# A change to a kernel

A Trainium2 kernel in raw Bass. Each change is traced through the code before it is run; then its result is given, and at the end why.

## The inputs

From the reference program:

~~~python
kernel_name = 'mk_gnn_resnorm_d2_gnn_r8_2f79fb'
~~~

The reference program's inputs, by name, type and shape:

~~~text
x: float32 [6250, 96]
src: int32 [106250]
dst: int32 [106250]
edge_attr_96: float32 [106250, 96]
L0_gnn_W_pre: float32 [96, 96]
L0_gnn_b_pre: float32 [96]
L0_gnn_W1: float32 [96, 96]
L0_gnn_b1: float32 [96]
L0_gnn_W2: float32 [96, 96]
L0_gnn_b2: float32 [96]
L1_gnn_W_lin: float32 [96, 96]
L1_gnn_b_lin: float32 [96]
L1_gnn_W_root: float32 [96, 96]
L1_gnn_b_root: float32 [96]
~~~

## The kernel

This version passes the check below. Parts that the changes do not touch are left out, as marked.

~~~python
from contextlib import ExitStack
import concourse.bass as bass
from concourse import mybir
F32 = mybir.dt.float32
BF16 = mybir.dt.bfloat16
I32 = mybir.dt.int32
ALU = mybir.AluOpType
ACT = mybir.ActivationFunctionType
AX = mybir.AxisListType
P = 128
N_NODES, D = 6250, 96
N_EDGES = 106250
EPS = 1e-5
UT = 5
GU = 3
BODY_TILES = N_EDGES // P
REM = N_EDGES - BODY_TILES * P
UNITS = BODY_TILES // UT
TAILS = [P] * (BODY_TILES - UNITS * UT) + [REM]
ALL_UNITS = UNITS + 1
COLS = BODY_TILES + 1
WIDE = 22
GROUPS = WIDE + UNITS - WIDE * GU
GT = GU * UT
WIDE_COLS = WIDE * GT
LAST_COL = (UNITS - 1) * UT
WIN = 128
NARROW = 64
WINDOWS = -(-N_NODES // WIN)
GS, ES, MS = 8, 4, 5
EARLY = 5
EARLY_TILES = EARLY * UT
ROWS_AT = 12
CT = 4
CN = CT * P
NT = -(-N_NODES // P)
NP = NT * P
REST = N_NODES - (NT - 1) * P
WHOLE = tuple(range(0, NT, CT)) + (NT,)
FINE = (0,) + tuple(range(3, NT - 5, CT)) + (NT - 4, NT - 2, NT)
CHUNKS = len(WHOLE) - 1
CUTS = len(FINE) - 1
BATCHES = -(-EARLY_TILES // CT)
XT_AT = (0, 1, 4, 8, CHUNKS)
PHASES = (16, 8)
RATE, RATE_LAST = 1.25, (1.5, 2, 3, 3, 5, 8)
TWO_FROM = 8
LATER = 2
AHEAD = 108
ZS = 5
BY_VECTOR = 2
REUSED = 3
WD = 5
NW = N_NODES // WD
PAIRS = NW // 2
PK = -(-PAIRS // P)
WK = 2 * PK
KC = NT * WD
BP = 4
BUILDS = -(-PAIRS // BP)
GW = 25
GD = GW * WD
STORES = N_NODES // GD
DN = 2 * GD
SPANS = N_NODES // DN
PS = 8
SPLIT = 12
UPPER = N_NODES - SPLIT * DN
FLAG_AT = 1
BUILD_AT = 3
BUILD_STEP = 0.65
CREDIT = (11.0, 14.0)
LEAST = ((124, 8), (ALL_UNITS - 12, 4), (ALL_UNITS, 2))
SETS = (0, 5, 10, 15, 20, 25, 30, 35, 40, 45, 48, 50)
FINALS = len(SETS) - 1
ROWS = (slice(0, GD // 16 * 16), slice(GD // 16 * 16, GD))
EAGER = 5
EAGER_SPANS = SETS[EAGER] // 2
LOADED = (0, 1, 2, 3, 7, 4, 5, 6)
LOAD_AT, LOAD_STEP = 116, 4
assert REM > 0 and UT * D <= 512 and EARLY <= GS and NW * WD == N_NODES
assert NT % CT == 1 and len(TAILS) == 1 and SETS[-1] == STORES and STORES % 2 == 0 and STORES * GD == N_NODES
assert UNITS % 2 == 0
assert CUTS - 1 == next(c for c in range(CUTS) if FINE[c] == NT - 2) and FINE[CUTS - 2] == NT - 4
def needed(c):
    part = min(FINE[c + 1] * P, N_NODES) / N_NODES
    edges = N_EDGES * part + 4.4 * (N_EDGES * part * (1 - part)) ** 0.5 + 20
    units = min(-(-int(edges) // (P * UT)), UNITS)
    return GROUPS if c == CUTS - 1 else group_of(units - 1) + 1
def group_of(u):
    return min(u // GU if u < WIDE * GU else WIDE + u - WIDE * GU, GROUPS - 1)
def by_bank(u):
    return u % 2 == 0 and u < AHEAD
def reach(g):
    return WIN if g < WIDE else NARROW
def first_unit(g):
    return g * GU if g < WIDE else WIDE * GU + g - WIDE
def last_unit(g):
    return UNITS if g == GROUPS - 1 else first_unit(g + 1) - 1
def sizes(u):
    return [P] * UT if u < UNITS else TAILS
def tiles_of_cut(c):
    return FINE[c + 1] - FINE[c]
def last_pair_of(k):
    return (k * GW + GW - 1) // 2
def span_end(e):
    return DN * e + DN
def span_chunk(e):
    return next(c for c in range(CUTS) if FINE[c + 1] * P >= span_end(e))
def phases_of(c):
    return [p for p in range(PHASES[0]) if c < TWO_FROM or p not in (3, 14, 15)]
def schedule():
    order, pieces, runs = [], [], []
    added = [min(last_unit(g) + LATER, ALL_UNITS) for g in range(GROUPS)]
    steps = {u: [] for u in range(ALL_UNITS)}
    at = 0
# ... lines 117 to 127 left out
    def upto(e):
        return min(known, CUTS - 2 if e < EAGER_SPANS else CUTS - 1)
    def begin(e):
        to = upto(e)
        is_apart = span_chunk(e) >= known
        takes = None if is_apart else apart[e]
        apart[e] = len(runs) if is_apart else None
        runs.append([e, None, is_apart, takes])
        return [(e, c, len(runs) - 1, c == summed[e], c == to - 1) for c in range(summed[e], to)]
    def emit_piece(u):
        e, c, r, first, last = open_run.pop(0)
        order.append(("piece", len(pieces)))
        pieces.append((e, c, r, first, last))
        runs[r][1] = len(pieces) - 1
        summed[e] = c + 1
        if last:
            waiting.append((u, r))
    def pick(u, least):
        best, most = None, least - 1
        for e in range(SPANS):
            ready = span_chunk(e) < known or e >= SPLIT
            if ready and stored[2 * e + 1] + 4 <= u:
                gain = FINE[upto(e)] - FINE[summed[e]]
                if gain > most:
                    best, most = e, gain
        return best
    def flush(u):
        while waiting and waiting[0][0] < u:
            order.append(("dense", waiting.pop(0)[1]))
    def next_piece(u, least):
        if not open_run:
            e = pick(u, least)
            if e is not None:
                while len(waiting) > 2:
                    order.append(("dense", waiting.pop(0)[1]))
                open_run.extend(begin(e))
        if open_run:
            emit_piece(min(u, UNITS))
    order += [("meta", 0), ("edges", 0)]
    for u in range(ALL_UNITS):
        if u < AHEAD:
            order += [("add", g) for g in range(WIDE, GROUPS) if added[g] == u]
            order.append(("unit", u))
        else:
            order.append(("sums", u))
        if u >= ALL_UNITS - GS:
            order.append(("back", u - (ALL_UNITS - GS)))
        if u == FLAG_AT:
            order.append(("flag", 0))
# ... lines 177 to 188 left out
        for i in range(slots):
# ... lines 190 to 196 left out
            if AHEAD <= u + 1 < ALL_UNITS:
                if i == 2:
                    order += [("add", g) for g in range(WIDE, GROUPS) if added[g] == u + 1]
                elif i == 3:
                    order.append(("hot", u + 1))
                elif i == 5:
                    order.append(("product", u + 1))
            if i < len(pairs):
                order.append(("pair", pairs[i]))
                for k in range(STORES):
                    if last_pair_of(k) == pairs[i]:
                        stored[k] = u + 1
            if credit >= CT:
                was = len(pieces)
                if open_run or not (waiting and u <= built + 1):
                    next_piece(u, next(n for until, n in LEAST if u < until))
                if len(pieces) > was:
                    credit -= tiles_of_cut(pieces[-1][1])
                else:
                    credit = min(credit, 2.0 * CT)
    order += [("add", g) for g in range(GROUPS) if added[g] == ALL_UNITS]
    order += [("load", c) for c in range(FINALS) if c not in LOADED]
    while open_run or pick(2 * ALL_UNITS, 1) is not None:
        next_piece(2 * ALL_UNITS, 1)
    flush(2 * ALL_UNITS)
    def step1(c, *ps):
        order.extend(("step1", p, c) for p in ps)
    behind = {0: ((0, 0), (0, 1)), 1: ((0, 2),), 5: ((0, 3), (0, 4), (1, 0), (1, 1)), 12: ((1, 2),)}
    for p in phases_of(CUTS - 1):
        order.append(("step0", p, CUTS - 1))
        order.extend(("step1",) + step for step in behind.get(p, ()))
    done = [x[2] for x in order if x[0:2] == ("step1", 1)]
    for c in range(FINALS + 2):
        if c < FINALS:
            if c >= EAGER:
                step1(c, 0)
            elif c not in done:
                step1(c, 1)
            step1(c, 2, 3)
        if 1 <= c <= FINALS:
            step1(c - 1, 4, 5)
        if c >= 2:
            step1(c - 2, 6, 7)
    return order, pieces, runs, apart
def build(nc, x, xT_in, src, dst, first, tile_first, tile_rows, edge, edge_tail, W_pre, b_pre, W1, b1, W2, b2,
          WlinT, b_lin, WrootT, b_root, out):
    with ExitStack() as ctx:
        def sb(name, shape, dt=F32):
            return ctx.enter_context(nc.sbuf_tensor(name, shape, dt))
        def sem(name):
            return ctx.enter_context(nc.semaphore(name))
        def sems(name):
            return [sem(name + "_r0"), sem(name + "_r1")]
        table = [nc.dram_tensor("table_h", (NP, D), F32).ap(),
                 nc.dram_tensor("table_t", (NP, D), F32).ap()]
        x2_hbm = nc.dram_tensor("x2_hbm", (NP, D), F32).ap()
        counts_hbm = nc.dram_tensor("counts_hbm", (STORES, P, NT * GD), BF16).ap()
# ... lines 254 to 266 left out
        def hot_b(j):
            return hots[:, j % 2, 0:BP * P * 2].rearrange("p (i b w) -> p i b w", i=BP, w=2)
        def hot_k(j):
            return hots[:, j % 2, BP * P * 2:].rearrange("p (i k w) -> p i k w", i=BP, w=2)
        def scratch(raw, q, dt=F32):
            return raw[:, q * WK * P:(q + 1) * WK * P].bitcast(dt).rearrange("p (k e) -> p k e", e=P)
# ... lines 273 to 281 left out
        dsts = sb("dsts", [P, COLS], I32)
        base = sb("base", [P, GROUPS], I32)
        rel = sb("rel", [P, COLS])
        taken = sb("taken", [P, GROUPS])
        ident = sb("ident", [P, P])
        iota = sb("iota", [P, 256])
# ... lines 288 to 296 left out
        w_root = sb("w_root", [D + 1, D])
        gath = sb("gath", [P, GS * UT, D])
        edg = sb("edg", [P, ES, UT, D])
        msg = sb("msg", [P, MS, UT, D + 1])
        onehot = sb("onehot", [P, MS, UT, WIN])
        rooms = {c: room for room, sets in ((counts_raw[:], (0, 1, 2, 3, 7)), (hots_raw[:], (4, 5, 6)),
# ... lines 303 to 306 left out
        for c in range(FINALS):
            tiles = 2 * tiles_of_cut(CUTS - 1) if c < EAGER else tiles_of_cut(CUTS - 1)
            words = (SETS[c + 1] - SETS[c]) * tiles * GD // 2
            at = taken_up.get(id(rooms[c]), 0)
            taken_up[id(rooms[c])] = at + words
# ... lines 312 to 338 left out
        def bank(name, shape):
            return ctx.enter_context(nc.psum_tensor(name, shape, F32))
# ... lines 341 to 387 left out
        s_xrows_kept = sem("s_xrows_kept")
        s_gath = [sem(f"s_gath{s}") for s in range(GS)]
        s_edge = [sem(f"s_edge{s}") for s in range(ES)]
        s_msg = sem("s_msg")
        s_eps = sem("s_eps")
        s_oh = sem("s_oh")
        s_seg = sem("s_seg")
        s_add = sem("s_add")
        s_cleared = sem("s_cleared")
# ... lines 397 to 404 left out
        s_lseg = sems("s_lseg")
        s_ladd = sems("s_ladd")
        s_xc = sem("s_xc")
        s_x1 = sem("s_x1")
        s_y1mm = sem("s_y1mm")
        s_x1n = sem("s_x1n")
        s_y1 = sem("s_y1")
        s_y2mm = sem("s_y2mm")
        s_y2 = sem("s_y2")
        s_zx = sem("s_zx")
        s_z = sem("s_z")
        s_x2 = sem("s_x2")
        s_x2t = sem("s_x2t")
        s_x2T = sem("s_x2T")
        s_tmm = sem("s_tmm")
        s_rmm = sem("s_rmm")
        s_t = sem("s_t")
        s_t1 = sem("s_t1")
        s_parts = sem("s_parts")
        s_xr = sem("s_xr")
        s_shipped = sem("s_shipped")
        s_back = [sem(f"s_back{s}") for s in range(GS)]
        s_aggn = sem("s_aggn")
        s_f = sem("s_f")
        s_shift = sem("s_shift")
        s_y = sem("s_y")
        s_y_rest = sem("s_y_rest")
        s_y_pool = sem("s_y_pool")
        s_out = [sem(f"s_out{s}") for s in range(ZS)]
        s_stat = sems("s_stat")
        s_mean = sems("s_mean")
        s_sum = sem("s_sum")
        s_mean_v = sem("s_mean_v")
        s_var = sems("s_var")
        s_sqrt = sems("s_sqrt")
        s_inv = sems("s_inv")
        order, pieces, runs, apart = schedule()
        def before(item, *of):
            return sum(1 for x in order[:order.index(item)] if x[0:len(of)] == of)
        def added_before(item):
            return before(item, "add")
        def sums_at(u):
            return order.index(("sums", u) if u >= AHEAD else ("unit", u))
        def rooted_before(item):
            return sum(1 for x in order[:order.index(item)] if x[0] == "step0" and x[1] == phases_of(x[2])[-1])
# ... lines 450 to 455 left out
        def bank_of(r):
            if r < one_bank:
                return 1
            return (r - one_bank) % 2 if r < two_banks else (r - two_banks) % 3
        def sums(r):
            return (bank_q[0], bank_q[1], edges_ps)[bank_of(r)]
        def run_before(r):
            return max((v for v in range(r) if bank_of(v) == bank_of(r)), default=None)
        def set_nodes(c):
            return slice(SETS[c] * GD, SETS[c + 1] * GD)
        def chunks_of(c):
            return sum(1 for f in range(CUTS) if FINE[f] * P < set_nodes(c).stop)
        def is_apart(k):
            return apart[k // 2] is not None
        def tiles_in(c, cuts=FINE):
            return cuts[c + 1] - cuts[c]
        def again_0(step):
            for c in range(CUTS):
                for p in phases_of(c):
                    step(p, CUTS + c, c)
        def again_1(step):
            for c in range(FINALS):
                for p in range(PHASES[1]):
                    step(p, FINALS + c, c)
        def out_before(n, c):
            each = 16 * len(ROWS)
            return each * (n // FINALS * len(range(c % ZS, FINALS, ZS)) + c // ZS)
        def back_count(n, c):
            return 16 * (n // FINALS * len(range(c % GS, FINALS, GS)) + c // GS + 1)
        def x_count(n):
            return 32 * (n + 1) + 16 * ((n + 1) // CUTS)
        def nodes_of(c, cuts=FINE):
            return slice(cuts[c] * P, cuts[c + 1] * P)
        def tiles_of(c, cuts=FINE):
            return slice(cuts[c], cuts[c + 1])
        def flat(a):
            return a.rearrange("p t d -> p (t d)")
        def rows_of(tab, c, cuts=FINE):
            return tab[nodes_of(c, cuts), :].rearrange("(t p) d -> p t d", p=P)
        def by_tile(bank, tiles, d=D):
            return bank[:, 0:tiles * d].rearrange("p (t d) -> p t d", d=d)
        def place_of(c):
            return (ALL_UNITS + c) % GS
        def back(c):
            return gath[0:GD, place_of(c) * UT:place_of(c) * UT + tiles_in(c, SETS)]
        def by_rows(tab, c):
            return tab[set_nodes(c), :].rearrange("(t p) d -> p t d", p=GD)
        def by_vector(c):
            return c >= FINALS - BY_VECTOR
        def of_its_kind(n, c):
            return n // FINALS * BY_VECTOR + c - (FINALS - BY_VECTOR) if by_vector(c) else \
                n // FINALS * (FINALS - BY_VECTOR) + c
        def set_bank(c):
            return (bank_q[0], bank_q[1], edges_ps, seg, seg_odd, bank_a, bank_b)[c % 7]
        def group_sum(g):
            return (seg, seg_odd)[g % 2][0:D + 1, 0:reach(g)]
        def turned_set(c):
            return set_bank(c)[0:GD, 0:tiles_in(c, SETS) * (D + 1)].rearrange("p (t d) -> p t d", d=D + 1)
        def per_node(v, tiles):
            return v.unsqueeze(2).to_broadcast([P, tiles, D])
        def gathers_before(u):
            return sum(16 * len(sizes(v)) for v in range(EARLY, u + 1) if v % GS == u % GS)
        def edges_landed(u):
            return sum(16 * (1 if v < UNITS else len(TAILS)) for v in range(u + 1) if v % ES == u % ES)
        def batch(b):
            return range(b * CT, min((b + 1) * CT, EARLY_TILES))
        def second_bank(c):
            return bank_b if c >= TWO_FROM else bank_a
        def pair_bank(m):
            return (bank_q[0], bank_b)[m % 2]
        def pairs_in(j):
            return min(BP, PAIRS - j * BP)
        def slot_tiles(u):
            s = u % GS
            return slice(s * UT, s * UT + len(sizes(u)))
        def left_flag(eng):
            eng.wait_ge(s_flag, 1)
            reg = eng.alloc_register("left_flag")
            eng.reg_load(reg, flag[0:1, 0:1])
            return reg
        block = ctx.enter_context(nc.Block())
        @block.sync
        def _(sp):
# ... lines 539 to 548 left out
            def load_edges(u):
                s = u % ES
                if u < UNITS:
                    sp.dma_start(edg[:, s].rearrange("p j d -> p (j d)"),
                                 edge[u * P:(u + 1) * P, :]).then_inc(s_edge[s], 16)
                else:
                    for j, k in enumerate(TAILS):
                        sp.dma_start(edg[0:k, s, j, :], edge_tail[j * P:j * P + k, :]
                                     ).then_inc(s_edge[s], 16)
            def load_x(n, c):
                if n > 0:
                    sp.wait_ge(s_zx, n)
                whole = tiles_in(c) - (c == CUTS - 1)
                sp.dma_start(xc[:, 0:whole], x[FINE[c] * P:(FINE[c] + whole) * P, :].rearrange("(t p) d -> p t d", p=P)
                             ).then_inc(s_xc, 16)
                cols = min(tiles_in(c) * P, N_NODES - FINE[c] * P)
                sp.dma_start(xTc[0:D, 0:cols], xT_in[:, FINE[c] * P:FINE[c] * P + cols]).then_inc(s_xc, 16)
                if c == CUTS - 1:
                    sp.dma_start(xc[0:REST, whole], x[N_NODES - REST:N_NODES, :]).then_inc(s_xc, 16)
            for u in range(ES):
                load_edges(u)
            for c in range(CHUNKS):
                sp.wait_ge(s_h, c + 1)
                sp.dma_start(rows_of(table[0], c, WHOLE),
                             h_out[:, c % 4, 0:tiles_in(c, WHOLE) * D].rearrange("p (t d) -> p t d", d=D)
                             ).then_inc(s_tab[c % 4], 16)
            for dst_tile, src_ap in ((w1[:], W1), (b1c[:], b1),
# ... lines 576 to 581 left out
            def store_counts(k):
                sp.wait_ge(s_kept, last_pair_of(k) + 1)
                sp.dma_start(counts_hbm[k], counts[:, k % 2].rearrange("p a n -> p (a n)")
                             ).then_inc(s_store[k % 2], 16)
            def load_piece(q):
                e, c = pieces[q][:2]
                for s in range(2):
                    sp.wait_ge(s_store[s], 16 * (e + 1))
                if q >= PS:
                    sp.wait_ge(s_used, q - PS + 1)
                cols = slice(FINE[c] * GD, FINE[c + 1] * GD)
                sp.dma_start(piece[:, q % PS, :, 0:tiles_in(c) * GD],
                             counts_hbm[2 * e:2 * e + 2, :, cols].rearrange("h b n -> b h n")
                             ).then_inc(s_piece[q % PS], 16)
            def load_last(c):
                if c in (0, 1, 2, 3, 7):
                    for s in range(2):
                        sp.wait_ge(s_store[s], 16 * len(range(s, STORES, 2)))
                elif c in (4, 5, 6):
                    sp.wait_ge(s_pair, PAIRS)
                    for s in range(2):
                        sp.wait_ge(s_store[s], 16 * len(range(s, STORES, 2)))
                else:
                    sp.wait_ge(s_msg, ALL_UNITS)
                cols = slice(FINE[CUTS - 2 if c < EAGER else CUTS - 1] * GD, NT * GD)
                sp.dma_start(last_counts[c].rearrange("p (h n) -> p h n", n=cols.stop - cols.start),
                             counts_hbm[SETS[c]:SETS[c + 1], :, cols].rearrange("h b n -> b h n")
                             ).then_inc(s_load[c], 16)
            def load_back(n, c):
                sp.wait_ge(s_xr, 16 * (n // FINALS * CUTS + chunks_of(c)))
                if c >= GS:
                    sp.wait_ge(s_out[c - GS], out_before(n, c - GS) + 16 * len(ROWS))
                elif n < FINALS:
                    sp.wait_ge(s_msg, ALL_UNITS - GS + c + 1)
                else:
                    sp.wait_ge(s_ladd[1], ALL_UNITS * WINDOWS + 1)
                sp.dma_start(back(c), by_rows(x2_hbm, c)).then_inc(s_back[c % GS], 16)
            def step_0(p, n, c):
                tiles = tiles_in(c)
                if p == 0 and n >= CUTS:
                    load_x(n, c)
                if p == 6 and n < CUTS - 1:
                    load_x(n + 1, c + 1)
                if p == 11:
                    sp.wait_ge(s_x2, n + 1)
                    sp.dma_start(rows_of(x2_hbm, c), xr[:, 0:tiles, 0:D]).then_inc(s_xr, 16)
                if p == 13 and n >= CUTS:
                    sp.wait_ge(s_t, n + 1)
                    sp.dma_start(rows_of(table[1], c), z[:, 1, 0:tiles]).then_inc(s_shipped, 16)
            def step_1(p, n, c):
                if p == 0 and n >= FINALS and c < GS:
                    load_back(n, c)
                if p == 7:
                    sp.wait_ge(s_y, n + 1)
                    if by_vector(c):
                        sp.wait_ge(s_y_rest, of_its_kind(n, c) + 1)
                    else:
                        sp.wait_ge(s_y_pool, of_its_kind(n, c) + 1)
                    rows = by_rows(out, c)
                    for part in ROWS:
                        sp.dma_start(rows[part], back(c)[part]).then_inc(s_out[c % ZS], 16)
                    if GS + c - REUSED < FINALS and c >= REUSED:
                        load_back(n + GS - REUSED, c + GS - REUSED)
            stores_sent, loaded, ahead = 0, 0, PS
            for item in order:
                what = item[0]
                if what in ("unit", "product"):
                    if item[1] + ES < ALL_UNITS:
                        sp.wait_ge(s_msg, item[1] + 1)
                        load_edges(item[1] + ES)
                elif what == "store":
                    store_counts(item[1])
                    stores_sent += 1
                elif what == "piece":
                    ahead = min(item[1] + PS, len(pieces))
                while loaded < ahead and 2 * pieces[loaded][0] + 2 <= stores_sent:
                    load_piece(loaded)
                    loaded += 1
                if what == "step0":
                    step_0(item[1], item[2], item[2])
                elif what == "load":
                    load_last(item[1])
                elif what == "back":
                    load_back(item[1], item[1])
                elif what == "step1":
                    step_1(item[1], item[2], item[2])
            flag_reg = left_flag(sp)
            with sp.If_ne(flag_reg, 0):
# ... lines 670 to 677 left out
                again_0(step_0)
                for s in range(ZS):
                    sp.wait_ge(s_out[s], out_before(FINALS, s))
                again_1(step_1)
                for s in range(ZS):
                    sp.wait_ge(s_out[s], out_before(2 * FINALS, s))
            for s in range(ZS):
                sp.wait_ge(s_out[s], out_before(FINALS, s))
        @block.gpsimd
        def _(pool):
# ... lines 688 to 713 left out
            for u in range(EARLY, ALL_UNITS):
                if u >= GS:
                    pool.wait_ge(s_msg, u - GS + 1)
                for j, k in enumerate(sizes(u)):
                    t = u * UT + j
                    pool.indirect_dma_start(
                        gath[0:k, u % GS * UT + j, :], None, table[0],
                        bass.IndirectOffsetOnAxis(ap=srcs[0:k, t:t + 1], axis=0)
                    ).then_inc(s_gath[u % GS], 16)
            def mean_and_var(n, c):
                s, tiles = c + 1, tiles_in(c, SETS)
                even, dev_even, odd, dev_odd = (bns[0:GD, s, 0:tiles, q] for q in (1, 2, 4, 5))
                m, g, q, v, eps = (t[0:GD, s, 0:tiles] for t in (mean, gap, gap_sq, spread, eps_degs))
# ... lines 727 to 738 left out
            def last_tile(n, c):
                t = tiles_in(c, SETS) - 1
                row = back(c)[:, t, :]
                pool.wait_ge(s_shift, n + 1)
                pool.tensor_scalar(row, row, inv[0:GD, c + 1, t:t + 1], shift[0:GD, c + 1, t:t + 1],
                                   ALU.mult, ALU.add).then_inc(s_y_pool, 1)
            def final_by_pool(n):
                for c in range(FINALS - BY_VECTOR + 2):
                    if c < FINALS - BY_VECTOR:
                        mean_and_var(n + c, c)
                    if c >= 2:
                        last_tile(n + c - 2, c - 2)
# ... lines 751 to 772 left out
        def _(act):
# ... lines 774 to 776 left out
            for c in range(CHUNKS):
                act.wait_ge(s_hmm, c + 1)
                if c >= 4:
                    act.wait_ge(s_tab[c % 4], 16 * (c // 4))
                n = tiles_in(c, WHOLE) * D
                act.activation(h_out[:, c % 4, 0:n], (bank_b, bank_q[0])[c % 2][:, 0:n], ACT.Gelu
                               ).then_inc(s_h, 1)
# ... lines 784 to 796 left out
            def keep_windows():
                for q in range(5):
                    act.wait_ge(s_turned, q + 1)
                    turned = (bank_q[0], bank_q[1], edges_ps, bank_a, bank_b)[q][:]
                    act.copy(kb[:, q * 512:(q + 1) * 512].rearrange("e (k p w) -> e k w p", k=2, w=2),
                             turned.rearrange("e (k w p) -> e k w p", k=2, w=2)).then_inc(s_kb, 1)
            def keep_pair(m):
                counted = pair_bank(m)[:, 0:2 * KC].rearrange("p (w a n) -> p a w n", w=2, n=WD)
                (k, i), (k_last, _) = divmod(2 * m, GW), divmod(2 * m + 1, GW)
                act.wait_ge(s_pair, m + 1)
                if (i == 0 or k_last != k) and k_last >= 2:
                    act.wait_ge(s_store[k_last % 2], 16 * (k_last // 2))
                if k_last == k:
                    act.copy(counts[:, k % 2, :, i * WD:(i + 2) * WD].rearrange("p a (w n) -> p a w n", w=2), counted
                             ).then_inc(s_kept, 1)
                else:
                    act.copy(counts[:, k % 2, :, i * WD:], counted[:, :, 0])
                    act.copy(counts[:, k_last % 2, :, 0:WD], counted[:, :, 1]).then_inc(s_kept, 1)
            def step_0(p, n, c):
                tiles = tiles_in(c)
                if p == 2:
                    act.wait_ge(s_y1mm, n + 1)
                    if n > 0:
                        act.wait_ge(s_y2mm, n)
                    act.activation(y1[0:D, 0:tiles * P], bank_a[0:D, 0:tiles * P], ACT.Gelu,
                                   bias=b1c[:, 0:1]).then_inc(s_y1, 1)
                if p == 6:
                    act.wait_ge(s_y2mm, n + 1)
                    if n > 0:
                        act.wait_ge(s_z, n)
                    act.activation(flat(y2[:, 0:tiles]), bank_a[:, 0:tiles * D], ACT.Gelu).then_inc(s_y2, 1)
                if p == 8:
                    act.wait_ge(s_var[0], n + 1)
                    if n > 0:
                        act.wait_ge(s_xr, 16 * n)
                    act.activation(inv[:, 0, 0:tiles], spread[:, 0, 0:tiles], ACT.Sqrt)
                    act.activation(xr[:, 0:tiles, D], degs[:, 0:tiles], ACT.Sqrt).then_inc(s_sqrt[0], 1)
                if p == 11:
                    act.wait_ge(s_x2t, n + 1)
                    if n > 0:
                        act.wait_ge(s_rmm, n)
                    act.copy(x2T[:, 0:tiles * P], second_bank(c)[0:D + 1, 0:tiles * P]).then_inc(s_x2T, 1)
            def step_1(p, n, c):
                s, tiles = c + 1, tiles_in(c, SETS)
                if p == 4:
                    if by_vector(c):
                        act.wait_ge(s_mean_v, of_its_kind(n, c) * 3 + 3)
                    else:
                        act.wait_ge(s_var[1], of_its_kind(n, c) + 1)
                    act.activation(inv[0:GD, s, 0:tiles], spread[0:GD, s, 0:tiles], ACT.Sqrt, scale=1.0 / D
                                   ).then_inc(s_sqrt[1], 1)
                if p == 6:
                    act.wait_ge(s_shift, n + 1)
                    for t in range((tiles + 1) // 2 if by_vector(c) else tiles - 1):
                        last = act.activation(back(c)[:, t, :], back(c)[:, t, :], ACT.Identity,
                                              bias=shift[0:GD, s, t:t + 1], scale=inv[0:GD, s, t:t + 1])
                    last.then_inc(s_y, 1)
            def copy_edges(u):
                if u > 0:
                    act.wait_ge(s_msg, u - 1)
                else:
                    act.wait_ge(s_kb, 3)
                act.wait_ge(s_edge[u % ES], edges_landed(u))
                if u < UNITS:
                    act.copy(edges_ps[:, 0:UT * D], edg[:, u % ES].rearrange("p j d -> p (j d)")).then_inc(s_eps, 1)
                else:
                    for j, k in enumerate(TAILS):
                        last = act.copy(edges_ps[0:k, j * D:(j + 1) * D], edg[0:k, u % ES, j, :])
                    last.then_inc(s_eps, 1)
# ... lines 866 to 887 left out
        def general_dve(dve, r, rows):
# ... lines 889 to 894 left out
            def general_unit(g, ks):
# ... lines 896 to 898 left out
                if r == 0:
                    dve.wait_ge(s_lgath[0], g * (16 * UT) + 16 * tiles)
                    dve.wait_ge(s_ledge, g * 16 + 16 * (tiles if ks is TAILS else 1))
                    if ks is TAILS:
                        for j, rows_j in enumerate(ks):
                            last = dve.tensor_tensor(msg[0:rows_j, 0, j, 0:D], gath[0:rows_j, j, :],
                                                     edg[0:rows_j, 0, j, :], ALU.mult)
                        last.then_inc(s_lmsg, 1)
                    else:
                        dve.tensor_tensor(msg[:, 0, 0:tiles, 0:D], gath[:, 0:tiles],
                                          edg[:, 0, 0:tiles], ALU.mult).then_inc(s_lmsg, 1)
                with dve.Fori(0, WINDOWS) as w:
# ... lines 911 to 929 left out
        def node_stage_0(dve, p, n, c):
            tiles = tiles_in(c)
            rows, mean_0, spread_0 = z[:, 0, 0:tiles], mean[:, 0, 0:tiles], spread[:, 0, 0:tiles]
            if p == 0:
# ... lines 934 to 984 left out
                dve.wait_ge(s_inv[0], n + 1)
                if n > CUTS:
                    dve.wait_ge(s_shipped, 16 * (n - CUTS))
                dve.tensor_tensor(t, by_tile(bank_a, tiles), by_node, ALU.mult)
                dve.tensor_tensor(high, by_tile(bank_a, tiles), by_node, ALU.mult).then_inc(s_t, 1)
                dve.wait_ge(s_t, n + 1)
                dve.tensor_tensor(rest, t, high, ALU.subtract)
                dve.tensor_tensor(middle, t, high, ALU.subtract).then_inc(s_t1, 1)
                dve.wait_ge(s_t1, n + 1)
                dve.tensor_tensor(low, rest, middle, ALU.subtract).then_inc(s_parts, 1)
            if p == phases_of(c)[-1]:
                dve.wait_ge(s_rmm, n + 1)
                dve.wait_ge(s_x1, n + 1)
                if n < CUTS:
                    dve.wait_ge(s_add, added_before(("step0", p, c)))
                dve.tensor_copy(sumT[0:D, nodes_of(c)], second_bank(c)[0:D, 0:tiles * P]).then_inc(s_base, 1)
        def node_stage_1(dve, p, n, c):
            s, tiles = c + 1, tiles_in(c, SETS)
            rows = back(c)
            if p == 3:
                dve.wait_ge(s_aggn, n + 1)
                dve.wait_ge(s_back[c % GS], back_count(n, c))
                if c < 2:
                    dve.wait_ge(s_parts, n // FINALS * CUTS + CUTS)
                turned = turned_set(c)
                dve.tensor_scalar(eps_degs[0:GD, s, 0:tiles], turned[:, :, D], 1.0, EPS * D, ALU.max, ALU.mult)
                dve.scalar_tensor_tensor(out=rows, in0=turned[:, :, 0:D], scalar=0.0,
                                         in1=back(c), op0=ALU.max, op1=ALU.add
                                         ).then_inc(s_f, 1)
                dve.wait_ge(s_f, n + 1)
                for t in range(tiles):
                    last = dve.bn_stats(bns[0:GD, s, t, :], rows[:, t, :])
                last.then_inc(s_stat[1], 1)
            if p == 3 and by_vector(c):
                k = of_its_kind(n, c)
                even, dev_even, odd, dev_odd = (bns[0:GD, s, 0:tiles, q] for q in (1, 2, 4, 5))
                m, g, q, v, eps = (t[0:GD, s, 0:tiles] for t in (mean, gap, gap_sq, spread, eps_degs))
                dve.wait_ge(s_stat[1], n + 1)
                dve.tensor_tensor(g, even, odd, ALU.subtract)
                dve.tensor_tensor(v, dev_even, dev_odd, ALU.add).then_inc(s_mean_v, 1)
                dve.tensor_tensor(m, even, odd, ALU.add)
                dve.wait_ge(s_mean_v, k * 3 + 1)
                dve.scalar_tensor_tensor(out=q, in0=g, scalar=D / 4.0, in1=g, op0=ALU.mult, op1=ALU.mult)
# ... lines 1028 to 1043 left out
        def _(dve):
# ... lines 1045 to 1048 left out
            for q in range(4):
                dve.memset(xT[D:D + 1, XT_AT[q] * CN:min(XT_AT[q + 1] * CN, NP)], 1.0).then_inc(s_ones, 1)
            dve.memset(msg[:, :, :, D:D + 1], 1.0)
            dve.memset(xTc[D:D + 1, :], 1.0)
            dve.memset(y1[D:D + 1, :], 1.0)
# ... lines 1054 to 1083 left out
            dve.tensor_tensor(
                rel[:, WIDE_COLS:COLS - 1].rearrange("p (g j) -> p g j", j=UT),
                dsts[:, WIDE_COLS:COLS - 1].rearrange("p (g j) -> p g j", j=UT),
                base[:, WIDE:GROUPS].unsqueeze(2).to_broadcast([P, GROUPS - WIDE, UT]),
                ALU.subtract)
            dve.tensor_tensor(rel[0:REM, COLS - 1:COLS], dsts[0:REM, COLS - 1:COLS],
                              base[0:REM, GROUPS - 1:GROUPS], ALU.subtract)
            dve.tensor_tensor(taken[:], taken[:], base[:], ALU.subtract).then_inc(s_rel, 1)
            dve.wait_ge(s_rel, 2)
# ... lines 1093 to 1105 left out
            def hot(u):
                s = u % MS
                if u >= MS:
                    dve.wait_ge(s_seg, group_of(u - MS) + 1)
                w = reach(group_of(u))
                if u < UNITS:
# ... lines 1112 to 1121 left out
            def multiply(u):
# ... lines 1123 to 1131 left out
                else:
                    dve.wait_ge(s_gath[u % GS], gathers_before(u))
                if u < UNITS:
                    dve.tensor_tensor(
                        msg[:, s, :, 0:D], gath[:, slot_tiles(u), :], edges, ALU.mult).then_inc(s_msg, 1)
                else:
                    for j, k in enumerate(TAILS):
                        last = dve.tensor_tensor(msg[0:k, s, j, 0:D], gath[0:k, u % GS * UT + j, :],
                                                 edges[0:k, j, :], ALU.mult)
                    last.then_inc(s_msg, 1)
            def add(g):
                b = dve.value_load(base[0:1, g:g + 1], min_val=0, max_val=N_NODES - 1)
                dve.wait_ge(s_seg, g + 1)
                if g > 0:
                    dve.wait_ge(s_add, g)
# ... lines 1147 to 1157 left out
                def wait():
                    dve.wait_ge(s_merge, next(in_order))
                def by_pair(t):
                    return t.rearrange("p (k w) e -> p k w e", w=2)
                def twice_each(t):
                    return t.unsqueeze(2).to_broadcast([P, PK, 2, P])
                def second(t):
                    return by_pair(t)[:, :, 1]
# ... lines 1166 to 1199 left out
            def judge():
                dve.wait_ge(s_extT, 1)
                dve.tensor_reduce(worst[:, 0:1], bank_a[0:1, 0:3 * P], AX.X, ALU.max)
                dve.tensor_reduce(worst[:, 1:2], bank_a[0:1, 3 * P:4 * P], AX.X, ALU.add).then_inc(s_ext, 1)
                dve.wait_ge(s_ext, 5)
                dve.tensor_scalar(worst[:, 2:3], worst[:, 1:2], -1.0, float(N_EDGES), ALU.mult, ALU.add
                                  ).then_inc(s_ext, 1)
                dve.wait_ge(s_ext, 6)
                dve.tensor_tensor(worst[:, 3:4], worst[:, 0:1], worst[:, 2:3], ALU.max).then_inc(s_ext, 1)
                dve.wait_ge(s_ext, 7)
                dve.tensor_scalar(flag[:], worst[:, 3:4], 0.0, None, ALU.is_gt).then_inc(s_flag, 1)
            def build_hots(j):
                n, w = pairs_in(j), j * BP * 2
                keys, blocks = (kb[:, q * WK * P + w:q * WK * P + w + 2 * n].rearrange("p (i w) -> p i w", w=2)
                                for q in range(2))
                if j == 0:
                    dve.wait_ge(s_kb, 5)
                if j >= 2:
                    dve.wait_ge(s_pair, (j - 1) * BP)
                dve.tensor_tensor(hot_b(j)[:, 0:n], iota_b.unsqueeze(1).to_broadcast([P, n, P, 2]),
                                  blocks.unsqueeze(2).to_broadcast([P, n, P, 2]), ALU.is_equal)
                dve.tensor_tensor(hot_k(j)[:, 0:n], iota_k.unsqueeze(1).to_broadcast([P, n, KC, 2]),
                                  keys.unsqueeze(2).to_broadcast([P, n, KC, 2]), ALU.is_equal).then_inc(s_hots, 1)
# ... lines 1223 to 1265 left out
                    def step_again(p, n, c, r=r):
                        (node_stage_0, node_stage_1)[r](dve, p, n, c)
# ... lines 1268 to 1270 left out
        def _(pe):
            pe.wait_ge(s_wpre, 32)
            def hold(semaphore, value):
                pe.wait_ge(semaphore, value)
                pe.ldweights(w_pre[:].bitcast(BF16)[:, 0:P])
            parts_known = [0]
            def hold_parts(c):
                if c + 1 > parts_known[0]:
                    hold(s_parts, c + 1)
                    parts_known[0] = c + 1
            def product(bank, left_T, w, tiles):
                for t in range(tiles):
                    last = pe.matmul(bank[:, t * D:(t + 1) * D], left_T[:, t * P:(t + 1) * P], w[:],
                                     start=True, stop=True)
                return last
            for c in range(CHUNKS):
# ... lines 1287 to 1289 left out
                if c >= 2:
                    pe.wait_ge(s_h, c - 1)
                product((bank_b, bank_q[0])[c % 2], xT[:, nodes_of(c, WHOLE)], w_pre, tiles_in(c, WHOLE)
                        ).then_inc(s_hmm, 1)
            pe.wait_ge(s_const, 1)
# ... lines 1295 to 1311 left out
            def unit(u):
# ... lines 1313 to 1317 left out
                for j, k in enumerate(sizes(u)):
                    last = pe.matmul(group_sum(g), msg[0:k, u % MS, j, :],
                                     onehot[0:k, u % MS, j, 0:reach(g)],
                                     start=(u == first_unit(g) and j == 0),
                                     stop=(u == last_unit(g) and j == n - 1))
                if u == last_unit(g):
                    last.then_inc(s_seg, 1)
            def turn_windows():
                hold(s_h, CHUNKS + BATCHES)
# ... lines 1327 to 1338 left out
            def count_pair(m):
                j, i = m // BP, m % BP
                if i == 0:
                    hold(s_hots, j + 1)
                if m < 2:
                    pe.wait_ge(s_kb, (1, 5)[m])
                else:
                    pe.wait_ge(s_kept, m - 1)
                for w in range(2):
                    last = pe.matmul(pair_bank(m)[:, w * KC:(w + 1) * KC], hot_b(j)[:, i, :, w], hot_k(j)[:, i, :, w],
                                     start=True, stop=True)
                last.then_inc(s_pair, 1)
            def begin_run(r):
                if run_before(r) is not None:
                    hold(s_dense, run_before(r) + 1)
                elif bank_of(r) == 2:
                    hold(s_msg, last_copied + 1)
                elif bank_of(r) == 1:
                    hold(s_kb, 2)
                else:
                    hold(s_kept, PAIRS)
            def sum_piece(q):
# ... lines 1361 to 1364 left out
                pe.wait_ge(s_piece[q % PS], 16 * (q // PS + 1))
                for i in range(tiles_in(c)):
                    rows = piece[:, q % PS, :, i * GD:(i + 1) * GD]
                    for part in range(3):
                        mm = pe.matmul(sums(r)[0:D, 0:DN], parts[:, FINE[c] + i, part, :], rows,
                                       start=(first and i == 0 and part == 0),
                                       stop=(last and i == tiles_in(c) - 1 and part == 2))
                mm.then_inc(s_used, 1)
            def step_0(p, n, c):
                tiles = tiles_in(c)
                if p == 1:
                    if n > 0:
                        hold(s_t, n)
                        hold(s_base, n)
                    else:
                        hold(s_kb, 5)
                        hold(s_flag, 1)
                    pe.wait_ge(s_x1, n + 1)
                    pe.matmul(bank_a[0:D, 0:tiles * P], w1[:], colsT[0:D, 0:tiles * P],
                              start=True, stop=True).then_inc(s_y1mm, 1)
                if p == (1 if c >= TWO_FROM else 3):
                    if c < TWO_FROM:
                        pe.wait_ge(s_y1, n + 1)
                    else:
                        pe.wait_ge(s_kept, PAIRS)
                    for t in range(tiles):
                        last = pe.transpose(second_bank(c)[:, t * (D + 1):(t + 1) * (D + 1)],
                                            colsT[:, t * P:(t + 1) * P], ident[0:D + 1, 0:D + 1])
                    last.then_inc(s_x1n, 1)
                if p == 5:
                    if c < TWO_FROM:
                        hold(s_zx, n + 1)
                    pe.wait_ge(s_y1, n + 1)
                    product(bank_a, y1, w2, tiles).then_inc(s_y2mm, 1)
                if p == 10:
                    pe.wait_ge(s_x2, n + 1)
                    for t in range(tiles):
                        last = pe.transpose(second_bank(c)[0:D + 1, t * P:(t + 1) * P], xr[:, t, :], ident[:])
                    last.then_inc(s_x2t, 1)
                if p == 12:
                    pe.wait_ge(s_x2T, n + 1)
                    product(bank_a, x2T, w_lin, tiles).then_inc(s_tmm, 1)
                if p == (12 if c >= TWO_FROM else 14):
                    if c < TWO_FROM:
                        pe.wait_ge(s_t, n + 1)
                    pe.matmul(second_bank(c)[0:D, 0:tiles * P], w_root[:], x2T[:, 0:tiles * P],
                              start=True, stop=True).then_inc(s_rmm, 1)
            def turn_set(n, c):
                if n < FINALS:
                    hold(s_dense, len(runs))
                    hold(s_add, GROUPS)
                    hold(s_base, chunks_of(c))
                else:
# ... lines 1418 to 1420 left out
                elif c >= 5:
                    hold(s_t, n // FINALS * CUTS + CUTS)
                    hold(s_base, n // FINALS * CUTS + CUTS)
                tiles = tiles_in(c, SETS)
                for t in range(tiles):
                    k = SETS[c] + t
                    last = pe.matmul(set_bank(c)[:, t * (D + 1):(t + 1) * (D + 1)],
                                     sumT[:, k * GD:k * GD + P], ident[0:D + 1, 0:D + 1], start=(t == 0),
# ... lines 1429 to 1451 left out
            def step_1(p, n, c):
                if p == 0:
                    last = turn_set(n, c)
                    if n >= FINALS:
                        last.then_inc(s_aggn, 1)
                if p == 1 and n < FINALS:
                    add_counts(c, CUTS - 2)
                if p == 2 and n < FINALS:
                    add_counts(c, CUTS - 1).then_inc(s_aggn, 1)
# ... lines 1461 to 1496 left out
def kernel(**inputs):
# ... lines 1498 to 1501 left out
    def edge_columns(e):
        body = e[:BODY_TILES * P].reshape(BODY_TILES, P).T
        return body, e[BODY_TILES * P:].reshape(REM, 1)
    def padded_tiles(e, fill):
        return np.concatenate([e, np.full((COLS + 2) * P - N_EDGES, fill, e.dtype)]).reshape(COLS + 2, P)
# ... lines 1507 to 1524 left out
    d = {k: nc.dram_tensor(f"in_{k}", v.shape, mybir.dt.from_np(v.dtype), kind="ExternalInput").ap()
         for k, v in arrays.items()}
    out = nc.dram_tensor("out_y", (N_NODES, D), F32, kind="ExternalOutput").ap()
# ... lines 1528 to 1534 left out
~~~

## The check

Each version is built for the chip and then run in the instruction-level simulator with its race detector on. The run must end, and the outputs must be finite and agree with the reference within bounds. A version can fail by a data race, a semaphore race, a deadlock, NaN or inf, wrong values, a read of memory that it has not written, or a refusal by the build. The simulator fills memory that was never written with NaN and refuses most reads of bytes that still belong to an earlier tile. The race detector takes semaphore waits and drains, with what follows from them, as order. Queue order serves between TensorE's matmuls and transposes, except in the row-tile case below; on another engine it does not order a compute instruction's write after an earlier compute instruction's read, whatever the distance. It also counts as data races, when nothing orders them, two engines on one PSUM bank and 32-partition quadrant, reads included; two matmuls from different row tiles of one tiling mode into one bank and quadrant; and two Pool instructions in which different Q7 cores both read or both write the same 16 partitions, the cores being counted from each operand's start partition. A wait on an engine's compute instruction covers its earlier compute instructions. Most reads of SBUF or PSUM bytes last written under another tensor's name are refused, padding included.

## Change 1, to the kernel above

~~~diff
--- before.py
+++ after.py
@@ -49,7 +49,6 @@
 AHEAD = 108
 ZS = 5
 BY_VECTOR = 2
-REUSED = 3
 WD = 5
 NW = N_NODES // WD
 PAIRS = NW // 2
@@ -216,6 +215,7 @@
                     credit = min(credit, 2.0 * CT)
     order += [("add", g) for g in range(GROUPS) if added[g] == ALL_UNITS]
     order += [("load", c) for c in range(FINALS) if c not in LOADED]
+    order += [("back", c) for c in range(GS, FINALS)]
     while open_run or pick(2 * ALL_UNITS, 1) is not None:
         next_piece(2 * ALL_UNITS, 1)
     flush(2 * ALL_UNITS)
@@ -497,6 +497,8 @@
         def place_of(c):
             return (ALL_UNITS + c) % GS
         def back(c):
+            if c >= GS:
+                return msg[0:GD, c - GS, 0:tiles_in(c, SETS), 0:D]
             return gath[0:GD, place_of(c) * UT:place_of(c) * UT + tiles_in(c, SETS)]
         def by_rows(tab, c):
             return tab[set_nodes(c), :].rearrange("(t p) d -> p t d", p=GD)
@@ -609,8 +611,8 @@
                              ).then_inc(s_load[c], 16)
             def load_back(n, c):
                 sp.wait_ge(s_xr, 16 * (n // FINALS * CUTS + chunks_of(c)))
-                if c >= GS:
-                    sp.wait_ge(s_out[c - GS], out_before(n, c - GS) + 16 * len(ROWS))
+                if c >= GS and n < FINALS:
+                    sp.wait_ge(s_seg, GROUPS)
                 elif n < FINALS:
                     sp.wait_ge(s_msg, ALL_UNITS - GS + c + 1)
                 else:
@@ -629,7 +631,7 @@
                     sp.wait_ge(s_t, n + 1)
                     sp.dma_start(rows_of(table[1], c), z[:, 1, 0:tiles]).then_inc(s_shipped, 16)
             def step_1(p, n, c):
-                if p == 0 and n >= FINALS and c < GS:
+                if p == 0 and n >= FINALS:
                     load_back(n, c)
                 if p == 7:
                     sp.wait_ge(s_y, n + 1)
@@ -640,8 +642,6 @@
                     rows = by_rows(out, c)
                     for part in ROWS:
                         sp.dma_start(rows[part], back(c)[part]).then_inc(s_out[c % ZS], 16)
-                    if GS + c - REUSED < FINALS and c >= REUSED:
-                        load_back(n + GS - REUSED, c + GS - REUSED)
             stores_sent, loaded, ahead = 0, 0, PS
             for item in order:
                 what = item[0]
~~~

### Trace

1. Hunks in order.
 - `REUSED` goes.
 - `schedule` gains `("back", c)` for c in 8, 9, 10, after the `load` items and before the tail pieces.
 - `back(c)` for c >= 8 becomes `msg[0:GD, c - GS, 0:tiles, 0:D]`, slots 0 to 2.
 - `load_back` for c >= 8 and n < FINALS waits `s_seg >= GROUPS` in place of an `s_out` wait.
 - `step_1` p == 0 reloads every c in the second pass.
 - `step_1` p == 7 no longer issues the reuse loads.

2. Shapes of the new view. SETS gives set 8 = 40..45 (5 tiles), set 9 = 45..48 (3), set 10 = 48..50 (2). `msg` is [128, 5, 5, 97], so slots 0..2 with up to 5 tiles of 96 columns, partitions 0..124, fit. DMA, VectorE, ScalarE and Pool may all address SBUF. Legal.

3. Do older readers of `msg` conflict with the new loads? The units' matmuls read `msg`, and `last.then_inc(s_seg, 1)` sits on each group's last matmul. Matmuls complete in program order, so `s_seg >= GROUPS` covers every unit's read. VectorE's multiplies precede those matmuls. The ones in column D are untouched, because the view stops at 0:D. That settles the first pass.

4. Values of the other wait: `s_xr >= 16 * chunks_of(c)`. N_NODES = 6250, so NT = 49 and FINE = 0, 3, 7, ..., 39, 43, 45, 47, 49, giving CUTS = 14. `chunks_of` counts f with FINE[f]*128 < stop.
 - c = 0: stop 625; starts 0 and 384 count, so 2 chunks, value 32.
 - c = 7: stop 5000; 39*128 = 4992 counts, so 11 chunks, 176.
 - c = 8: stop 5625; 43*128 = 5504 counts, 5760 does not, so 12, value 192.
 - c = 9: stop 6000; 5760 counts, 6016 does not, so 13, value 208.
 - c = 10: stop 6250; 6016 counts, so 14, value 224.

5. Who raises `s_xr` to 224? The printed increment is in SP's own `step_0`: `if p == 11: sp.wait_ge(s_x2, n + 1)` and then the store to `x2_hbm` with `.then_inc(s_xr, 16)`. The fourteenth is chunk 13's, p = 11.

6. Where is that item in `order` relative to `("back", 10)`? The new line follows the `load` line. After it come the tail pieces, `flush`, and only then `for p in phases_of(CUTS - 1): order.append(("step0", p, CUTS - 1))`. phases_of(13) drops 3, 14, 15, so p = 11 is there, later. SP walks `order` from front to back; at `("back", 10)` it executes `load_back(10, 10)` and waits for 224. The store that gives the last 16 lies behind that wait in SP's own instruction stream. The Trainium skill says DMA engines do not wait on semaphores; the wait is held on the issuing sequencer before dispatch, so SP cannot pass it.

7. Could another increment rescue it? Some schedule lines (177 to 188) are left out, but chunk 13's phases are appended unconditionally at the end. `needed(13)` returns GROUPS, the end of all groups, and `before(...)` counts one item for each step. `again_0` sits after the whole loop under the flag, on SP too. Nothing printed gives a fourteenth increment earlier. Before the change the load of set 10 came from `step_1` p == 7 of c = 5, after all of chunk 13's step0 items, so no such cycle existed.

8. Is a semaphore race possible too? `s_back[c % GS]` is shared by c = 0 and c = 8. The old chain through `s_out` ordered load 8 behind VectorE's use of load 0. Now load 8 waits only on `s_xr` and `s_seg`, so VectorE's `s_back[0] >= 16` for c = 0 can be met by increments of both loads. The removed `s_out` wait carried that order, so this is a second fault.

9. Is that wait reached while SP is stuck? It sits in `node_stage_1` p == 3, after `s_aggn`, which needs `turn_set` and its `hold(s_dense, len(runs))`. That needs every piece summed. Pieces are loaded by SP at most PS = 8 ahead. Chunk 12 needs about unit 161 of 166 before it starts, so the 20 spans with e >= 5 get their chunk-12 piece largely in the tail, behind the new back items. PE should starve in `s_piece` waits before VectorE comes to p == 3; the exact tail count depends on left-out lines.

10. Second pass: `load_back` for c >= 8 waits `s_ladd[1]`, the same branch as for the others. The intermediate `s_out` waits on SP cover the old stores. The general path is partly left out and is not reached first.

11. Weighing: SP waiting for its own later store is certain on every schedule; the shared `s_back` counts are a race that would probably not be met beforehand. The forecast is a deadlock at set 10's load.

Verdict before the run: it deadlocks (chance of passing: 3 in 100).

### Result

The version failed with a semaphore race.

~~~text
SemaphoreRace: DVE (I-12414) waits for semaphore $224 s_back0 >= 16, which can be met by SP (I-1741) (incremented it to 16) and also by SP (I-1899) (incremented it to 32): on hardware the wait may pass after either.
~~~

## Why change 1 failed

Another version passed the same check. Against the failing version:

~~~diff
--- before.py
+++ after.py
@@ -47,7 +47,8 @@
 TWO_FROM = 8
 LATER = 2
 AHEAD = 108
-ZS = 5
+ZS = 2
+LAST_BACKS = 2
 BY_VECTOR = 2
 WD = 5
 NW = N_NODES // WD
@@ -215,7 +216,7 @@
                     credit = min(credit, 2.0 * CT)
     order += [("add", g) for g in range(GROUPS) if added[g] == ALL_UNITS]
     order += [("load", c) for c in range(FINALS) if c not in LOADED]
-    order += [("back", c) for c in range(GS, FINALS)]
+    order += [("back", c) for c in range(GS, FINALS - LAST_BACKS)]
     while open_run or pick(2 * ALL_UNITS, 1) is not None:
         next_piece(2 * ALL_UNITS, 1)
     flush(2 * ALL_UNITS)
@@ -225,6 +226,7 @@
     for p in phases_of(CUTS - 1):
         order.append(("step0", p, CUTS - 1))
         order.extend(("step1",) + step for step in behind.get(p, ()))
+    order += [("back", c) for c in range(FINALS - LAST_BACKS, FINALS)]
     done = [x[2] for x in order if x[0:2] == ("step1", 1)]
     for c in range(FINALS + 2):
         if c < FINALS:
@@ -423,7 +425,7 @@
         s_parts = sem("s_parts")
         s_xr = sem("s_xr")
         s_shipped = sem("s_shipped")
-        s_back = [sem(f"s_back{s}") for s in range(GS)]
+        s_back = [sem(f"s_back{c}") for c in range(FINALS)]
         s_aggn = sem("s_aggn")
         s_f = sem("s_f")
         s_shift = sem("s_shift")
@@ -480,8 +482,8 @@
         def out_before(n, c):
             each = 16 * len(ROWS)
             return each * (n // FINALS * len(range(c % ZS, FINALS, ZS)) + c // ZS)
-        def back_count(n, c):
-            return 16 * (n // FINALS * len(range(c % GS, FINALS, GS)) + c // GS + 1)
+        def back_count(n):
+            return 16 * (n // FINALS + 1)
         def x_count(n):
             return 32 * (n + 1) + 16 * ((n + 1) // CUTS)
         def nodes_of(c, cuts=FINE):
@@ -617,7 +619,7 @@
                     sp.wait_ge(s_msg, ALL_UNITS - GS + c + 1)
                 else:
                     sp.wait_ge(s_ladd[1], ALL_UNITS * WINDOWS + 1)
-                sp.dma_start(back(c), by_rows(x2_hbm, c)).then_inc(s_back[c % GS], 16)
+                sp.dma_start(back(c), by_rows(x2_hbm, c)).then_inc(s_back[c], 16)
             def step_0(p, n, c):
                 tiles = tiles_in(c)
                 if p == 0 and n >= CUTS:
@@ -1003,7 +1005,7 @@
             rows = back(c)
             if p == 3:
                 dve.wait_ge(s_aggn, n + 1)
-                dve.wait_ge(s_back[c % GS], back_count(n, c))
+                dve.wait_ge(s_back[c], back_count(n))
                 if c < 2:
                     dve.wait_ge(s_parts, n // FINALS * CUTS + CUTS)
                 turned = turned_set(c)
~~~

`back` counters are shared modulo eight: `s_back[c % GS]` serves sets 0 and 8. Load 0 takes `s_back0` to 16 and load 8 takes it to 32, while VectorE waits `back_count` = 16 for set 0.

The change replaced set 8's wait on `s_out[c - GS]` by `s_seg >= GROUPS`, and issues the load before the tail. Neither remaining wait (`s_xr >= 192`, `s_seg`) follows VectorE's set 0 wait or load 0's increment, so either increment can meet it. These are likely I-1741 and I-1899; only their semaphore and values are printed. In the passing kernel, set 0's output stores, which follow its VectorE work, had to finish first.

The rule behind the message: an increment that a wait does not count must be ordered after that wait or after the increments that it counts. The repair cures it: `s_back` has FINALS semaphores, `load_back` raises `s_back[c]`, VectorE waits there, and `back_count(n)` is 16 per pass.

On a chip the count alone would not show that load 0 has landed. The Trainium skill says HWDGE posts 16 − k at once. With 125 partitions k = 5, so two loads in flight post 22 and satisfy 16 before any data lands. Load 0 goes out several units earlier (not run on a chip).

The trace in hindsight. Step 8 found the cause, including the removed `s_out` order. Step 11 wrongly ranked it second, on step 9's claim that PE starves before VectorE reaches its wait.

Step 9 took "20 spans with e >= 5". The code has `EAGER_SPANS = SETS[EAGER] // 2` = 25 // 2 = 12 of 25 spans, so 13 spans take chunk 12. `LEAST` allows two-tile pieces to the end, so some can precede the back items, and `ahead = item[1] + PS` lets SP load up to seven pieces beyond the last piece item it has passed.

VectorE's set 0 wait is in p = 3 of set 0, which the final loop puts after chunk 13's steps; but each engine walks `order` by itself, and up to that wait no engine but SP waits for the fourteenth `s_xr` increment (ScalarE's p = 8 of chunk 13 waits for 16 * 13). So SP's stall need not stop VectorE's set 0 wait if every piece was loaded before it (`turn_set` holds on all runs, and the tail count is not printed), and load 8 precedes the stall.

The cycle of steps 5 to 7 stands in the printed code; the run reported the race instead. The passing version lacks it: `LAST_BACKS = 2` sends sets 9 and 10 after chunk 13's steps.

To carry over. When a removed wait ordered a second DMA on a shared semaphore behind the consumer of the first, check whether both increments can now meet that consumer's wait. Before ranking a deadlock ahead of it, count what still runs while the stuck queue is held.
